# A change to a kernel

A Trainium2 kernel in Tile for eight cores. Each change is traced through the code before it is run; then its result is given, and at the end why.

## The inputs

From the reference program:

~~~python
kernel_name = 'mk_adj_preln_d2_adj_r2_ba2aaf'
~~~

The reference program's inputs, by name, type and shape, before any split over the cores:

~~~text
x: bfloat16 [32, 256, 128]
adj: bfloat16 [32, 256, 256]
L0_gnn_W: bfloat16 [128, 128]
L0_gnn_a: bfloat16 [256, 1]
L1_gnn_w_se: bfloat16 [3, 128]
L1_gnn_b_se: bfloat16 [3]
L1_gnn_conv1_w: bfloat16 [128, 128, 1]
L1_gnn_bn1_g: bfloat16 [128]
L1_gnn_bn1_b: bfloat16 [128]
L1_gnn_bn1_m: bfloat16 [128]
L1_gnn_bn1_v: bfloat16 [128]
L1_gnn_conv2_w: bfloat16 [128, 128, 17]
L1_gnn_bn2_g: bfloat16 [128]
L1_gnn_bn2_b: bfloat16 [128]
L1_gnn_bn2_m: bfloat16 [128]
L1_gnn_bn2_v: bfloat16 [128]
L1_gnn_w_msg: bfloat16 [128, 128]
L1_gnn_b_msg: bfloat16 [128]
L1_gnn_w_ih: bfloat16 [384, 256]
L1_gnn_b_ih: bfloat16 [384]
L1_gnn_w_hh: bfloat16 [384, 128]
L1_gnn_b_hh: bfloat16 [384]
~~~

## The kernel

This version passes the check below. Lines that stand in the diff are not repeated here, as marked.

~~~python
import concourse.tile as tile
from concourse import bass, mybir
from concourse.libnrt import (
    TRN2_NUM_CORES_PER_NODE,
    PhysicalAddress,
    get_dma_mask_from_physical,
    logical_to_physical_core_id,
)
BF = mybir.dt.bfloat16
F32 = mybir.dt.float32
ALU = mybir.AluOpType
ACTF = mybir.ActivationFunctionType
PE = mybir.EngineType.PE
POOL = mybir.EngineType.Pool
SP = mybir.EngineType.SP
EPS = 1e-5
CORES = 8
NB = 4
ROOT2 = 2.0 ** 0.5
# ... lines 20 to 25 stand in the diff
    x_v = ins["x"].rearrange("b (p t) f -> p b t f", t=2)
# ... lines 27 to 46 stand in the diff
        wih_sb = cp.tile([128, 3, 256], BF, name="wih_sb")
        whh_sb = cp.tile([128, 3, 128], BF, name="whh_sb")
        c2_sb = cp.tile([128, 128, 17], BF, name="c2_sb")
        vecs = cp.tile([32, 128], BF, name="vecs")
        bmsg = cp.tile([128, 128], BF, name="bmsg")
# ... lines 52 to 95 stand in the diff
        h1T = per_batch([128, 256], BF, "h1T")
# ... lines 97 to 189 stand in the diff
                else:
                    for t in range(2):
# ... lines 192 to 267 stand in the diff
                me = arm.logical % CORES
                base = arm.logical - me
                phys = [logical_to_physical_core_id(base + r, arm.node_id_4, trn_type="TRN2") for r in range(CORES)]
                masks = [get_dma_mask_from_physical(phys[r], phys[0]) for r in range(CORES)]
                to = PhysicalAddress.from_phys(phys[0], node_id=arm.node_id_4)
                if me:
                    for b in batches:
                        cc.remote_dma(recv[b][:, me], ot[b][:], remote_sem=cc.sems[b], pid=to.pnc,
                                      routing_id=to.rid, dma_engine_mask=masks[me])
                    continue
                if not started:
                    cc.wait_entry_barrier(synchronizes=[r[:] for r in recv])
                for b in batches:
                    Y.dma_start(out=out_v[b, :, 0], in_=ot[b][:].rearrange("p t f -> p (t f)"))
                for b in batches:
# ... lines 283 to 380 stand in the diff
~~~

## The check

Each version is built for the chip and then run in the instruction-level simulator with its race detector on. The run must end, and the outputs must be finite and agree with the reference within bounds. A version can fail by a data race, a semaphore race, a deadlock, NaN or inf, wrong values, a read of memory that it has not written, or a refusal by the build. The simulator fills memory that was never written with NaN and refuses most reads of bytes that still belong to an earlier tile. Tile gives a tile its slot at its first write; tiles of one tag take their slots in the order in which the code first writes them, while other ready work may be reordered; a deadlock over slots is found when the kernel is built.

## Change 1, to the kernel above

~~~diff
--- before.py
+++ after.py
@@ -20,6 +20,98 @@
 def input_shard_spec():
     ax = ("core_a", "core_b", "hbm")
     return {"x": (ax, None, None), "adj": (ax, None, None)}
+class Plan:
+    LAT = {"T": 190, "V": 150, "S": 150, "G": 90, "Y": 0}
+    BANKS = 8
+    def __init__(self):
+        self.ops = []
+        self.last_w = {}
+        self.readers = {}
+        self.arrival = {}
+    def op(self, eng, cost, r, w, fn, bias=0.0, ld=""):
+        i = len(self.ops)
+        after = max([self.arrival[k] for k in ld.split()], default=0.0)
+        r = " ".join([r] + ["ld_" + k for k in ld.split()])
+        preds = {}
+        for k in r.split():
+            if k in self.last_w:
+                preds[self.last_w[k]] = True
+            self.readers.setdefault(k, []).append(i)
+        for k in w.split():
+            for j in self.readers.get(k, []):
+                if j != i:
+                    preds.setdefault(j, True)
+            if k in self.last_w and self.last_w[k] != i:
+                preds[self.last_w[k]] = True
+            self.last_w[k] = i
+            self.readers[k] = []
+        banks = sorted({k for k in (r + " " + w).split() if k.startswith("#")})
+        self.ops.append(dict(i=i, e=eng, c=cost, p=[j for j in preds if j != i], fn=fn, banks=banks, bias=bias,
+                             after=after))
+    def order(self):
+        ops = self.ops
+        n = len(ops)
+        succ = [[] for _ in ops]
+        for o in ops:
+            for j in o["p"]:
+                succ[j].append(o["i"])
+        tail = [0.0] * n
+        for i in reversed(range(n)):
+            o = ops[i]
+            tail[i] = o["c"] + max([tail[j] + self.lat(o, ops[j]) for j in succ[i]], default=0.0)
+        left = [len(o["p"]) for o in ops]
+        ready = [o["after"] for o in ops]
+        uses = {}
+        for o in ops:
+            for k in o["banks"]:
+                uses[k] = uses.get(k, 0) + 1
+        held, freed = set(), []
+        free = {e: 0.0 for e in "TVSGY"}
+        cand = [i for i in range(n) if not left[i]]
+        res = []
+        bank_free = [0.0] * self.BANKS
+        ends = {}
+        while cand:
+            best = None
+            starts = {}
+            for i in cand:
+                o = ops[i]
+                st = max(ready[i], free[o["e"]])
+                new = [k for k in o["banks"] if k not in held]
+                if new:
+                    if len(new) > len(bank_free):
+                        continue
+                    st = max(st, sorted(bank_free)[len(new) - 1])
+                starts[i] = st
+            t0 = min(starts.values())
+            eng = min((starts[i], ops[i]["e"]) for i in starts)[1]
+            pick = max((i for i in starts if ops[i]["e"] == eng and starts[i] <= t0 + 1),
+                       key=lambda i: (tail[i] + ops[i]["bias"], -i))
+            o = ops[pick]
+            st = starts[pick]
+            end = st + o["c"]
+            free[o["e"]] = end
+            for k in o["banks"]:
+                if k not in held:
+                    held.add(k)
+                    bank_free.remove(min(bank_free))
+                ends[k] = max(ends.get(k, 0.0), end + self.LAT[o["e"]])
+                uses[k] -= 1
+                if not uses[k]:
+                    bank_free.append(ends[k])
+            cand.remove(pick)
+            res.append((st, pick))
+            for j in succ[pick]:
+                left[j] -= 1
+                ready[j] = max(ready[j], end + self.lat(o, ops[j]))
+                if not left[j]:
+                    cand.append(j)
+        assert len(res) == n, "no order fits the banks"
+        return [i for _, i in sorted(res, key=lambda x: x[0])], res
+    def lat(self, a, b):
+        if a["e"] == b["e"] and a["e"] in "TY":
+            return 0.0
+        return self.LAT[a["e"]]
 def kernel(tc: tile.TileContext, ins: dict, outs: list) -> None:
     nc = tc.nc
     out = outs[0]
@@ -27,20 +119,30 @@
     adj_v = ins["adj"].rearrange("b (p t) j -> p b t j", t=2)
     out_v = out.rearrange("(r b) (p t) f -> b p r (t f)", r=CORES, t=2)
     V, S, G, T, Y = nc.vector, nc.scalar, nc.gpsimd, nc.tensor, nc.sync
+    plan = Plan()
+    op = plan.op
     with (
         tc.sbuf_pool(name="const", bufs=1) as cp,
         tc.sbuf_pool(name="work", bufs=1) as wp,
         tc.psum_pool(name="ps", bufs=8) as pp,
     ):
-        def ps(name, dt=F32):
-            return pp.tile([128, 512 if dt == F32 else 1024], dt, name=name, tag="bank")
+        class Bank:
+            def __init__(self, name, dt=F32):
+                self.name, self.dt, self.tile = name, dt, None
+            @property
+            def t(self):
+                if self.tile is None:
+                    self.tile = pp.tile([128, 512 if self.dt == F32 else 1024], self.dt, name=self.name[1:], tag="bank")
+                return self.tile
         def per_batch(shape, dt, name):
             return [wp.tile(shape, dt, name=f"{name}{b}") for b in range(NB)]
         recv = per_batch([128, CORES, 2, 128], BF, "recv")
         cc_ctx = tc.collective(replica_groups=[list(range(CORES))], shared_outs=[r[:] for r in recv], sems=NB)
         cc = cc_ctx.__enter__()
-        x_sb = per_batch([128, 2, 128], BF, "x_sb")
-        adj_sb = per_batch([128, 2, 256], BF, "adj_sb")
+        x_all = wp.tile([128, NB, 2, 128], BF, name="x_all")
+        adj_all = wp.tile([128, NB, 2, 256], BF, name="adj_all")
+        x_sb = [x_all[:, b] for b in range(NB)]
+        adj_sb = [adj_all[:, b] for b in range(NB)]
         w_sb = cp.tile([128, 128], BF, name="w_sb")
         c1_sb = cp.tile([128, 128], BF, name="c1_sb")
         wm_sb = cp.tile([128, 128], BF, name="wm_sb")
@@ -52,44 +154,53 @@
         bse = cp.tile([128, 3], BF, name="bse")
         ident = cp.tile([128, 128], BF, name="ident")
         half_id = cp.tile([128, 128], BF, name="half_id")
-        ones = cp.tile([128, 128], BF, name="ones")
+        ones = cp.tile([128, 512], BF, name="ones")
         mhalf = cp.tile([128, 4], F32, name="mhalf")
         rows = {}
         for nm, k in (("b_ih", 3), ("b_hh", 3), ("bn1_g", 1), ("bn1_b", 1), ("bn1_m", 1), ("bn1_v", 1),
                       ("bn2_g", 1), ("bn2_b", 1), ("bn2_m", 1), ("bn2_v", 1), ("w_se", 3)):
             rows[nm] = (sum(k for _, k in rows.values()), k)
-        def load_vec(q, nm):
+        def load(q, cost, at, key, dst, src, r=""):
+            op(q, cost, r, "ld_" + key, lambda: {"Y": Y, "S": S, "G": G}[q].dma_start(out=dst, in_=src), bias=1e6)
+            plan.arrival[key] = at
+        def load_vec(q, cost, at, nm):
             r, k = rows[nm]
             src = ins["L1_gnn_" + nm]
-            q.dma_start(out=vecs[r:r + k, :], in_=src[:, :] if nm == "w_se" else src.rearrange("(g i) -> g i", g=k))
-        G.memset(vecs[:], 0.0)
-        G.memset(ones[:], 1.0)
-        G.affine_select(out=ident[:], in_=ones[:], compare_op=ALU.is_equal, fill=0.0,
-                        base=0, pattern=[[-1, 128]], channel_multiplier=1)
-        G.memset(mhalf[:], -0.5)
-        Y.dma_start(out=x_sb[0][:], in_=x_v[:, 0])
-        Y.dma_start(out=adj_sb[0][:], in_=adj_v[:, 0])
-        for b in range(1, NB):
-            Y.dma_start(out=x_sb[b][:], in_=x_v[:, b])
-            Y.dma_start(out=adj_sb[b][:], in_=adj_v[:, b])
-        Y.dma_start(out=w_sb[:], in_=ins["L0_gnn_W"][:, :])
-        Y.dma_start(out=c1_sb[:], in_=ins["L1_gnn_conv1_w"].rearrange("o i k -> o (i k)"))
-        Y.dma_start(out=wih_sb[:], in_=ins["L1_gnn_w_ih"].rearrange("(g o) i -> o g i", g=3))
-        Y.dma_start(out=whh_sb[:], in_=ins["L1_gnn_w_hh"].rearrange("(g o) i -> o g i", g=3))
-        for nm in ("bn2_g", "bn2_v", "bn2_m", "bn2_b", "bn1_g", "bn1_b"):
-            load_vec(S, nm)
-        S.dma_start(out=c2_sb[:], in_=ins["L1_gnn_conv2_w"][:, :, :])
-        for nm in ("bn1_m", "bn1_v", "w_se", "b_ih", "b_hh"):
-            load_vec(G, nm)
-        G.dma_start(out=wm_sb[:], in_=ins["L1_gnn_w_msg"][:, :])
-        G.dma_start(out=bmsg[:], in_=ins["L1_gnn_b_msg"].rearrange("(u f) -> u f", u=1).to_broadcast([128, 128]))
-        G.dma_start(out=bse[:], in_=ins["L1_gnn_b_se"].rearrange("(u f) -> u f", u=1).to_broadcast([128, 3]))
-        V.tensor_scalar(half_id[:], ident[:], 0.5, None, op0=ALU.mult)
+            load(q, cost, at, "v_" + nm, vecs[r:r + k, :], src[:, :] if nm == "w_se" else src.rearrange("(g i) -> g i", g=k), "vecs")
+        L = "L1_gnn_"
+        op("G", 100, "", "vecs", lambda: G.memset(vecs[:], 0.0), bias=2e6)
+        op("G", 300, "", "ones", lambda: G.memset(ones[:], 1.0), bias=2e6)
+        op("G", 200, "ones", "ident", lambda: G.affine_select(
+            out=ident[:], in_=ones[:, 0:128], compare_op=ALU.is_equal, fill=0.0, base=0, pattern=[[-1, 128]],
+            channel_multiplier=1), bias=2e6)
+        op("G", 60, "", "mhalf", lambda: G.memset(mhalf[:], -0.5), bias=2e6)
+        load("Y", 380, 2200, "x0", x_sb[0], x_v[:, 0])
+        load("Y", 380, 2800, "adj0", adj_sb[0], adj_v[:, 0])
+        load("Y", 380, 3200, "x1", x_sb[1], x_v[:, 1])
+        load("Y", 380, 3800, "adj1", adj_sb[1], adj_v[:, 1])
+        load("Y", 380, 4200, "w", w_sb[:], ins["L0_gnn_W"][:, :])
+        load("Y", 380, 4800, "x23", x_all[:, 2:4], x_v[:, 2:4])
+        load("Y", 380, 5500, "adj23", adj_all[:, 2:4], adj_v[:, 2:4])
+        load_vec("S", 400, 4000, "bn2_g")
+        load_vec("S", 400, 4000, "bn2_v")
+        load("S", 400, 7000, "c2", c2_sb[:], ins[L + "conv2_w"][:, :, :])
+        load("Y", 380, 7000, "c1", c1_sb[:], ins[L + "conv1_w"].rearrange("o i k -> o (i k)"))
+        for nm in ("bn2_m", "bn2_b", "bn1_g", "bn1_b", "bn1_m", "bn1_v", "w_se", "b_ih", "b_hh"):
+            load_vec("Y", 380, 8500, nm)
+        load("G", 500, 8500, "wm", wm_sb[:], ins[L + "w_msg"][:, :])
+        load("G", 500, 8500, "bse", bse[:], ins[L + "b_se"].rearrange("(u f) -> u f", u=1).to_broadcast([128, 3]))
+        load("G", 500, 8500, "bmsg", bmsg[:], ins[L + "b_msg"].rearrange("(u f) -> u f", u=1).to_broadcast([128, 128]))
+        load("Y", 380, 9500, "whh", whh_sb[:], ins[L + "w_hh"].rearrange("(g o) i -> o g i", g=3))
+        load("Y", 380, 10500, "wih", wih_sb[:], ins[L + "w_ih"].rearrange("(g o) i -> o g i", g=3))
+        op("V", 100, "ident", "half_id", lambda: V.tensor_scalar(half_id[:], ident[:], 0.5, None, op0=ALU.mult))
         adjT = per_batch([128, 2, 256], BF, "adjT")
         mskT = per_batch([128, 2, 256], BF, "mskT")
         zbc = per_batch([128, 256], BF, "zbc")
         rdeg = per_batch([128, 2], F32, "rdeg")
         zt = per_batch([128, 2], F32, "zt")
+        csum = per_batch([128, 1], F32, "csum")
+        gT = per_batch([128, 256], BF, "gT")
+        ex = per_batch([128, 2, 128], BF, "ex")
         h0 = per_batch([128, 2, 128], BF, "h0_")
         x1 = per_batch([128, 2, 128], BF, "x1_")
         h1p = per_batch([128, 2, 128], BF, "h1p")
@@ -97,93 +208,138 @@
         c1o = per_batch([128, 2, 136], BF, "c1o")
         xcv = per_batch([128, 256], BF, "xcv")
         uv = per_batch([128, 2, 132], BF, "uv")
+        sq3 = per_batch([128, 2, 3], F32, "sq3")
+        nq = per_batch([128, 2, 1], F32, "nq")
         uvT = per_batch([128, 2, 256], BF, "uvT")
         msg = per_batch([128, 2, 128], BF, "msg")
         aT = per_batch([128, 2, 256], BF, "aT")
         nmp = per_batch([128, 256], BF, "nmp")
+        rt = per_batch([128, 256], BF, "rt")
+        q_ = per_batch([128, 256], BF, "q")
+        zz = per_batch([128, 256], BF, "zz")
+        nn = per_batch([128, 256], BF, "nn")
+        dd = per_batch([128, 256], BF, "dd")
         ot = per_batch([128, 2, 128], BF, "ot")
-        def stats(src, b, tag):
-            st = wp.tile([128, 2, 6], F32, name=f"st{tag}{b}")
-            mv = wp.tile([128, 2, 2], F32, name=f"mv{tag}{b}")
-            rs = wp.tile([128, 2], F32, name=f"rs{tag}{b}")
-            for t in range(2):
-                V.bn_stats(st[:, t, :], src[:, t, :])
-            for t in range(2):
-                V.bn_aggr(mv[:, t, :], st[:, t, :])
-            V.tensor_scalar(rs[:], mv[:, :, 1], EPS, None, op0=ALU.add)
-            G.tensor_tensor(rs[:], rs[:], mhalf[:, 0:2], op=ALU.pow)
-            return mv, rs
+        st_ = {k: per_batch([128, 2, 6], F32, "st" + k) for k in "ab"}
+        mv_ = {k: per_batch([128, 2, 2], F32, "mv" + k) for k in "ab"}
+        rs_ = {k: per_batch([128, 2], F32, "rs" + k) for k in "ab"}
+        nb_ = per_batch([128, 2], F32, "nb")
+        cols = cp.tile([128, 32], F32, name="cols")
+        wse_t = cp.tile([128, 2, 3], BF, name="wse_t")
+        bn_s = cp.tile([128, 2], F32, name="bn_s")
+        bn_t = cp.tile([128, 2], F32, name="bn_t")
+        bn_b = cp.tile([128, 2], F32, name="bn_b")
+        brz = cp.tile([128, 2], F32, name="brz")
+        bhn = cp.tile([128, 1], F32, name="bhn")
+        bse2 = cp.tile([128, 2, 6], F32, name="bse2")
+        wT = cp.tile([128, 8, 128], BF, name="wT")
+        whT = cp.tile([128, 3, 128], BF, name="whT")
+        c2s = cp.tile([128, 128, 17], BF, name="c2s")
+        c2T = cp.tile([128, 17, 128], BF, name="c2T")
+        c1T, wmT = wT[:, 0, :], wT[:, 1, :]
+        ri, rh = rows["b_ih"][0], rows["b_hh"][0]
+        b_in = cols[:, ri + 2:ri + 3]
+        def wihT(g, c):
+            return wT[:, 2 + g * 2 + c, :]
+        def flat(a):
+            return a.rearrange("p a b -> p (a b)")
+        def mm(n):
+            return n / 2.1 + 4
+        def stats(src, b, k, key, ld=""):
+            st, mv, rs = st_[k][b], mv_[k][b], rs_[k][b]
+            for t in range(2):
+                op("V", 200, f"{key}{b}.{t}", f"st{k}{b}.{t}", lambda t=t: V.bn_stats(st[:, t, :], src[:, t, :]), ld=ld)
+            for t in range(2):
+                op("V", 75, f"st{k}{b}.{t}", f"mv{k}{b}.{t}", lambda t=t: V.bn_aggr(mv[:, t, :], st[:, t, :]))
+            op("V", 70, f"mv{k}{b}.0 mv{k}{b}.1", f"rs{k}{b}",
+               lambda: V.tensor_scalar(rs[:], mv[:, :, 1], EPS, None, op0=ALU.add))
+            op("G", 660, f"mhalf rs{k}{b}", f"rs{k}{b}", lambda: G.tensor_tensor(rs[:], rs[:], mhalf[:, 0:2], op=ALU.pow))
+        def norm1(b):
+            stats(x_sb[b], b, "a", "x", f"x{b}" if b < 2 else "x23")
+            mv, rs, nb = mv_["a"][b], rs_["a"][b], nb_[b]
+            op("V", 70, f"mva{b}.0 mva{b}.1 rsa{b}", f"nb{b}", lambda: V.scalar_tensor_tensor(
+                nb[:], mv[:, :, 0], -1.0, rs[:], op0=ALU.mult, op1=ALU.mult))
+            for t in range(2):
+                op("S", 385, f"nb{b} rsa{b}", f"h0{b}.{t}", lambda t=t: S.activation(
+                    h0[b][:, t, :], x_sb[b][:, t, :], ACTF.Relu, scale=rs[:, t:t + 1], bias=nb[:, t:t + 1]))
         def adjacency(b):
-            pa = ps("pa", BF)
+            ld = f"adj{b}" if b < 2 else "adj23"
+            pa = Bank(f"#pa{b}", BF)
             for s in range(2):
                 for t in range(2):
                     o = (s * 2 + t) * 128
-                    T.transpose(pa[:, o:o + 128], adj_sb[b][:, t, s::2], ident[:])
-            at = adjT[b][:].rearrange("p a b -> p (a b)")
+                    op("T", mm(128), "ident", f"{pa.name}", lambda s=s, t=t, o=o: T.transpose(
+                        pa.t[:, o:o + 128], adj_sb[b][:, t, s::2], ident[:]), ld=ld)
+            at_ = flat(adjT[b][:])
             if b == 0:
-                V.tensor_copy(at, pa[:, 0:512])
+                op("V", 330, pa.name, f"adjT{b}", lambda: V.tensor_copy(at_, pa.t[:, 0:512]))
             else:
-                S.copy(at, pa[:, 0:512])
-            V.tensor_scalar(mskT[b][:], adjT[b][:], 0.0, None, op0=ALU.is_gt)
-            pz = ps("pz")
+                op("S", 480, pa.name, f"adjT{b}", lambda: S.copy(at_, pa.t[:, 0:512]))
+            op("V", 200, f"adjT{b}", f"mskT{b}", lambda: V.tensor_scalar(mskT[b][:], adjT[b][:], 0.0, None, op0=ALU.is_gt))
+            pz = Bank(f"#pz{b}")
             for s in range(2):
-                T.matmul(pz[:, 0:256], lhsT=ones[:], rhs=mskT[b][:, s, :], start=(s == 0), stop=(s == 1))
-            S.activation(zbc[b][:], pz[:, 0:256], ACTF.Relu, scale=-1.0, bias=1.0)
-            pd = ps("pd")
-            for t in range(2):
+                op("T", mm(256), f"ones mskT{b}", pz.name, lambda s=s: T.matmul(
+                    pz.t[:, 0:256], lhsT=ones[:, 0:128], rhs=mskT[b][:, s, :], start=(s == 0), stop=(s == 1)))
+            op("S", 260, pz.name, f"zbc{b}", lambda: S.activation(zbc[b][:], pz.t[:, 0:256], ACTF.Relu, scale=-1.0, bias=1.0))
+            def degree():
+                for t in range(2):
+                    for s in range(2):
+                        T.matmul(pz.t[:, 256 + t:257 + t], lhsT=mskT[b][:, s, t * 128:(t + 1) * 128], rhs=ones[:, 0:1],
+                                 start=(s == 0), stop=(s == 1))
+            op("T", 100, f"ones mskT{b}", pz.name + "d " + pz.name, degree)
+            op("V", 70, pz.name + "d", f"zt{b}", lambda: V.tensor_scalar(
+                zt[b][:], pz.t[:, 256:258], 0.0, 256.0, op0=ALU.is_equal, op1=ALU.mult))
+            op("V", 70, pz.name + f"d zt{b}", f"zt{b}", lambda: V.tensor_tensor(
+                zt[b][:], zt[b][:], pz.t[:, 256:258], op=ALU.add))
+            op("V", 75, f"zt{b}", f"rdeg{b}", lambda: V.reciprocal(rdeg[b][:], zt[b][:]))
+        def attention(b):
+            pg = Bank(f"#pg{b}")
+            def colsum():
                 for s in range(2):
-                    T.matmul(pd[:, t:t + 1], lhsT=mskT[b][:, s, t * 128:(t + 1) * 128], rhs=ones[:, 0:1],
-                             start=(s == 0), stop=(s == 1))
-            V.tensor_scalar(zt[b][:], pd[:, 0:2], 0.0, 256.0, op0=ALU.is_equal, op1=ALU.mult)
-            V.tensor_tensor(zt[b][:], zt[b][:], pd[:, 0:2], op=ALU.add)
-            V.reciprocal(rdeg[b][:], zt[b][:])
-        def norm1(b):
-            mv, rs = stats(x_sb[b], b, "a")
-            nb = wp.tile([128, 2], F32, name=f"nb{b}")
-            V.scalar_tensor_tensor(nb[:], mv[:, :, 0], -1.0, rs[:], op0=ALU.mult, op1=ALU.mult)
-            for t in range(2):
-                S.activation(h0[b][:, t, :], x_sb[b][:, t, :], ACTF.Relu, scale=rs[:, t:t + 1], bias=nb[:, t:t + 1])
-        def attention(b):
-            pc = ps("pcs")
+                    T.matmul(pg.t[:, 256:257], lhsT=h0[b][:, s, :], rhs=ones[:, 0:1], start=(s == 0), stop=(s == 1))
+            op("T", 55, f"h0{b}.0 h0{b}.1 ones", pg.name + "c " + pg.name, colsum)
+            op("V", 70, pg.name + "c", f"csum{b}", lambda: V.tensor_copy(csum[b][:], pg.t[:, 256:257]))
             for s in range(2):
-                T.matmul(pc[:, 0:1], lhsT=h0[b][:, s, :], rhs=ones[:, 0:1], start=(s == 0), stop=(s == 1))
-            csum = wp.tile([128, 1], F32, name=f"csum{b}")
-            V.tensor_copy(csum[:], pc[:, 0:1])
-            pg = ps("pg")
-            for s in range(2):
-                T.matmul(pg[:, 0:256], lhsT=h0[b][:, s, :], rhs=mskT[b][:, s, :], start=(s == 0), stop=(s == 1))
-            gT = wp.tile([128, 256], BF, name=f"gT{b}")
-            V.scalar_tensor_tensor(gT[:], zbc[b][:], csum[:, 0:1], pg[:, 0:256], op0=ALU.mult, op1=ALU.add)
-            pu = ps("pu")
-            for t in range(2):
-                T.matmul(pu[:, t * 128:(t + 1) * 128], lhsT=gT[:, t * 128:(t + 1) * 128], rhs=w_sb[:],
-                         start=True, stop=True)
-            ex = wp.tile([128, 2, 128], BF, name=f"ex{b}")
-            for t in range(2):
-                S.activation(ex[:, t, :], pu[:, t * 128:(t + 1) * 128], ACTF.Exp, scale=rdeg[b][:, t:t + 1])
-            V.tensor_scalar(ex[:], ex[:], 1.0, -1.0, op0=ALU.min, op1=ALU.add)
-            for t in range(2):
-                V.scalar_tensor_tensor(x1[b][:, t, :], pu[:, t * 128:(t + 1) * 128], rdeg[b][:, t:t + 1],
-                                       ex[:, t, :], op0=ALU.mult, op1=ALU.max)
-            V.tensor_tensor(x1[b][:], x1[b][:], x_sb[b][:], op=ALU.add)
+                op("T", mm(256), f"h0{b}.{s} mskT{b}", pg.name, lambda s=s: T.matmul(
+                    pg.t[:, 0:256], lhsT=h0[b][:, s, :], rhs=mskT[b][:, s, :], start=(s == 0), stop=(s == 1)))
+            op("V", 400, f"zbc{b} csum{b} {pg.name}", f"gT{b}", lambda: V.scalar_tensor_tensor(
+                gT[b][:], zbc[b][:], csum[b][:, 0:1], pg.t[:, 0:256], op0=ALU.mult, op1=ALU.add))
+            pu = Bank(f"#pu{b}")
+            for t in range(2):
+                op("T", mm(128), f"gT{b}", f"{pu.name} {pu.name}.{t}", lambda t=t: T.matmul(
+                    pu.t[:, t * 128:(t + 1) * 128], lhsT=gT[b][:, t * 128:(t + 1) * 128], rhs=w_sb[:],
+                    start=True, stop=True), ld="w")
+            for t in range(2):
+                op("S", 250, f"{pu.name}.{t} {pu.name} rdeg{b}", f"ex{b}.{t}", lambda t=t: S.activation(
+                    ex[b][:, t, :], pu.t[:, t * 128:(t + 1) * 128], ACTF.Exp, scale=rdeg[b][:, t:t + 1]))
+            op("V", 140, "", f"ex{b}.0 ex{b}.1", lambda: V.tensor_scalar(ex[b][:], ex[b][:], 1.0, -1.0, op0=ALU.min, op1=ALU.add))
+            for t in range(2):
+                op("V", 265, f"{pu.name}.{t} {pu.name} ex{b}.{t} rdeg{b}", f"x1{b}.{t}", lambda t=t: V.scalar_tensor_tensor(
+                    x1[b][:, t, :], pu.t[:, t * 128:(t + 1) * 128], rdeg[b][:, t:t + 1],
+                    ex[b][:, t, :], op0=ALU.mult, op1=ALU.max))
+            op("V", 200, "", f"x1{b}.0 x1{b}.1", lambda: V.tensor_tensor(x1[b][:], x1[b][:], x_sb[b], op=ALU.add))
         def norm2(b):
-            mv, rs = stats(x1[b], b, "b")
-            for t in range(2):
-                V.tensor_scalar(h1p[b][:, t, :], x1[b][:, t, :], mv[:, t, 0:1], rs[:, t:t + 1],
-                                op0=ALU.subtract, op1=ALU.mult)
-            pt = ps("pt", BF)
-            for t in range(2):
-                T.transpose(pt[:, t * 128:(t + 1) * 128], h1p[b][:, t, :], ident[:])
-            V.tensor_scalar(h1T[b][:], pt[:, 0:256], 0.0, None, op0=ALU.max)
+            stats(x1[b], b, "b", "x1")
+            mv, rs = mv_["b"][b], rs_["b"][b]
+            pt = Bank(f"#pt{b}", BF)
+            for t in range(2):
+                op("V", 225, f"x1{b}.{t} mvb{b}.{t} rsb{b}", f"h1p{b}.{t}", lambda t=t: V.tensor_scalar(
+                    h1p[b][:, t, :], x1[b][:, t, :], mv[:, t, 0:1], rs[:, t:t + 1], op0=ALU.subtract, op1=ALU.mult))
+            for t in range(2):
+                op("T", mm(128), f"h1p{b}.{t}", pt.name, lambda t=t: T.transpose(
+                    pt.t[:, t * 128:(t + 1) * 128], h1p[b][:, t, :], ident[:]))
+            op("V", 200, pt.name, f"h1T{b}", lambda: V.tensor_scalar(h1T[b][:], pt.t[:, 0:256], 0.0, None, op0=ALU.max))
         def conv(b):
-            p1 = ps("p1")
-            T.matmul(p1[:, 0:256], lhsT=c1T, rhs=h1T[b][:], start=True, stop=True)
-            S.activation(c1o[b][:, :, 4:132], p1[:, 0:256].rearrange("p (a c) -> p a c", a=2), ACTF.Relu,
-                         scale=bn_s[:, 0:1], bias=bn_b[:, 0:1])
-            p2 = ps("p2")
-            p2v = p2[:, 0:256].rearrange("p (t q) -> p t q", t=2)
-            T.matmul(p2[:, 0:256], lhsT=ident[:], rhs=h1T[b][:], start=True, stop=False)
-            for k in range(17):
+            p1 = Bank(f"#p1{b}")
+            op("T", mm(256), f"wTc h1T{b}", p1.name, lambda: T.matmul(p1.t[:, 0:256], lhsT=c1T, rhs=h1T[b][:], start=True, stop=True))
+            op("S", 450, f"{p1.name} bn_s bn_b c1o{b}", f"c1o{b}", lambda: S.activation(
+                c1o[b][:, :, 4:132], p1.t[:, 0:256].rearrange("p (a c) -> p a c", a=2), ACTF.Relu,
+                scale=bn_s[:, 0:1], bias=bn_b[:, 0:1]))
+            p2 = Bank(f"#p2{b}")
+            op("T", mm(256), f"h1T{b} ident", p2.name, lambda: T.matmul(
+                p2.t[:, 0:256], lhsT=ident[:], rhs=h1T[b][:], start=True, stop=False))
+            def tap(k):
+                p2v = p2.t[:, 0:256].rearrange("p (t q) -> p t q", t=2)
                 if k % 2 == 0:
                     sh = 4 + (k - 8) // 2
                     T.matmul(p2v, lhsT=c2T[:, k, :], rhs=c1o[b][:, :, sh:sh + 128], start=False, stop=(k == 16))
@@ -192,76 +348,84 @@
                         sh = 4 + (t + k - 8 - (1 - t)) // 2
                         T.matmul(p2v[:, t, :], lhsT=c2T[:, k, :], rhs=c1o[b][:, 1 - t, sh:sh + 128],
                                  start=False, stop=False)
-            S.activation(xcv[b][:], p2[:, 0:256], ACTF.Relu, bias=bn_b[:, 1:2])
+            for k in range(17):
+                op("T", mm(256) + (4 if k % 2 else 0), f"c1o{b} c2T{k // 8}", p2.name, lambda k=k: tap(k), bias=-500)
+            op("S", 360, f"{p2.name} bn_b", f"xcv{b}", lambda: S.activation(xcv[b][:], p2.t[:, 0:256], ACTF.Relu, bias=bn_b[:, 1:2]))
         def similarity(b):
-            pS = ps("pS")
-            for t in range(2):
-                T.matmul(pS[:, t * 6:t * 6 + 6], lhsT=h1T[b][:, t * 128:(t + 1) * 128], rhs=wse_t[:].rearrange("p u k -> p (u k)"),
-                         start=True, stop=True)
-            V.scalar_tensor_tensor(uv[b][:, :, 0:6], pS[:, 0:12].rearrange("p (t k) -> p t k", t=2), ROOT2,
-                                   bse2[:], op0=ALU.mult, op1=ALU.add)
-            sq3 = wp.tile([128, 2, 3], F32, name=f"sq3{b}")
-            nq = wp.tile([128, 2, 1], F32, name=f"nq{b}")
-            V.scalar_tensor_tensor(sq3[:], uv[b][:, :, 0:3], -0.5, uv[b][:, :, 0:3], op0=ALU.mult, op1=ALU.mult)
-            V.tensor_reduce(out=nq[:, :, 0], in_=sq3[:], op=ALU.add, axis=mybir.AxisListType.X)
+            pS = Bank(f"#pS{b}")
+            def project():
+                for t in range(2):
+                    T.matmul(pS.t[:, t * 6:t * 6 + 6], lhsT=h1T[b][:, t * 128:(t + 1) * 128],
+                             rhs=wse_t[:].rearrange("p u k -> p (u k)"), start=True, stop=True)
+            op("T", 60, f"h1T{b} wse", pS.name, project)
+            op("V", 80, f"{pS.name} bse2 uv{b}", f"uv{b}", lambda: V.scalar_tensor_tensor(
+                uv[b][:, :, 0:6], pS.t[:, 0:12].rearrange("p (t k) -> p t k", t=2), ROOT2, bse2[:],
+                op0=ALU.mult, op1=ALU.add))
+            op("V", 70, f"uv{b}", f"sq3{b}", lambda: V.scalar_tensor_tensor(
+                sq3[b][:], uv[b][:, :, 0:3], -0.5, uv[b][:, :, 0:3], op0=ALU.mult, op1=ALU.mult))
+            op("V", 70, f"sq3{b}", f"nq{b}", lambda: V.tensor_reduce(
+                out=nq[b][:, :, 0], in_=sq3[b][:], op=ALU.add, axis=mybir.AxisListType.X))
             hi, lo = uv[b][:, :, 9:16:6], uv[b][:, :, 10:17:6]
-            nqb = nq[:].to_broadcast([128, 2, 2])
-            V.tensor_copy(hi, nqb)
-            V.tensor_tensor(lo, nqb, hi, op=ALU.subtract)
-            pT = ps("pT", BF)
+            nqb = nq[b][:].to_broadcast([128, 2, 2])
+            op("V", 70, f"nq{b}", f"uv{b}", lambda: V.tensor_copy(hi, nqb))
+            op("V", 70, f"nq{b}", f"uv{b}", lambda: V.tensor_tensor(lo, nqb, hi, op=ALU.subtract))
+            pT = Bank(f"#pT{b}", BF)
             for o in range(2):
                 for t in range(2):
-                    T.transpose(pT[:, (o * 2 + t) * 128:(o * 2 + t + 1) * 128], uv[b][:, t, o * 3:o * 3 + 128], ident[:])
-            V.tensor_copy(uvT[b][:].rearrange("p a b -> p (a b)"), pT[:, 0:512])
-            pm = ps("pm")
-            T.matmul(pm[:, 0:256], lhsT=ident[:], rhs=bmsg[:].rearrange("p (a f) -> p a f", a=1).to_broadcast([128, 2, 128]),
-                     start=True, stop=False)
-            for t in range(2):
-                T.matmul(pm[:, t * 128:(t + 1) * 128], lhsT=h1T[b][:, t * 128:(t + 1) * 128], rhs=wmT,
-                         start=False, stop=(t == 1))
-            S.activation(msg[b][:].rearrange("p a b -> p (a b)"), pm[:, 0:256], ACTF.Relu)
-            pe_ = ps("pe")
+                    op("T", mm(128), f"uv{b} ident", pT.name, lambda o=o, t=t: T.transpose(
+                        pT.t[:, (o * 2 + t) * 128:(o * 2 + t + 1) * 128], uv[b][:, t, o * 3:o * 3 + 128], ident[:]))
+            op("V", 330, pT.name, f"uvT{b}", lambda: V.tensor_copy(flat(uvT[b][:]), pT.t[:, 0:512]))
+            pm = Bank(f"#pm{b}")
+            op("T", mm(256), "ident", pm.name, lambda: T.matmul(
+                pm.t[:, 0:256], lhsT=ident[:], rhs=bmsg[:].rearrange("p (a f) -> p a f", a=1).to_broadcast([128, 2, 128]),
+                start=True, stop=False), ld="bmsg")
+            for t in range(2):
+                op("T", mm(128), f"h1T{b} wTc", pm.name, lambda t=t: T.matmul(
+                    pm.t[:, t * 128:(t + 1) * 128], lhsT=h1T[b][:, t * 128:(t + 1) * 128], rhs=wmT,
+                    start=False, stop=(t == 1)))
+            op("S", 260, pm.name, f"msg{b}", lambda: S.activation(flat(msg[b][:]), pm.t[:, 0:256], ACTF.Relu))
+            pe_ = Bank(f"#pe{b}")
             for s in range(2):
-                T.matmul(pe_[:, s * 256:(s + 1) * 256], lhsT=uvT[b][:, 0, s * 128:(s + 1) * 128], rhs=uvT[b][:, 1, :],
-                         start=True, stop=True)
-            S.activation(aT[b][:].rearrange("p a b -> p (a b)"), pe_[:], ACTF.Exp)
-            G.tensor_tensor(aT[b][:], aT[b][:], adjT[b][:], op=ALU.mult)
-            pn = ps("pn")
+                op("T", mm(256), f"uvT{b}", pe_.name, lambda s=s: T.matmul(
+                    pe_.t[:, s * 256:(s + 1) * 256], lhsT=uvT[b][:, 0, s * 128:(s + 1) * 128], rhs=uvT[b][:, 1, :],
+                    start=True, stop=True))
+            op("S", 480, pe_.name, f"aT{b}", lambda: S.activation(flat(aT[b][:]), pe_.t[:], ACTF.Exp))
+            op("G", 1110, f"adjT{b}", f"aT{b}", lambda: G.tensor_tensor(aT[b][:], aT[b][:], adjT[b][:], op=ALU.mult))
+            pn = Bank(f"#pn{b}")
             for s in range(2):
-                T.matmul(pn[:, 0:256], lhsT=msg[b][:, s, :], rhs=aT[b][:, s, :], start=(s == 0), stop=(s == 1))
-            S.copy(nmp[b][:], pn[:, 0:256])
+                op("T", mm(256), f"msg{b} aT{b}", pn.name, lambda s=s: T.matmul(
+                    pn.t[:, 0:256], lhsT=msg[b][:, s, :], rhs=aT[b][:, s, :], start=(s == 0), stop=(s == 1)))
+            op("S", 260, pn.name, f"nmp{b}", lambda: S.copy(nmp[b][:], pn.t[:, 0:256]))
         def gates(b):
             hT, xc, nm = h1T[b][:], xcv[b][:], nmp[b][:]
+            W, X, M, H = "wTi", f"xcv{b}", f"nmp{b}", f"h1T{b}"
             def gate(parts, name):
-                p = ps(name)
-                for i, (w, r) in enumerate(parts):
-                    T.matmul(p[:, 0:256], lhsT=w, rhs=r, start=(i == 0), stop=(i == len(parts) - 1))
-                return p[:, 0:256]
-            def buf(name):
-                return wp.tile([128, 256], BF, name=f"{name}{b}")
-            pr = gate([(whT[:, 0, :], hT), (wihT(0, 1), nm), (wihT(0, 0), xc)], "pr")
-            rt = buf("rt")
-            S.activation(rt[:], pr, ACTF.Tanh, scale=0.5, bias=brz[:, 0:1])
-            V.tensor_scalar(rt[:], rt[:], 1.0, None, op0=ALU.add)
-            pgn = gate([(whT[:, 2, :], hT)], "pgn")
-            q = buf("q")
-            V.scalar_tensor_tensor(q[:], pgn, bhn[:, 0:1], rt[:], op0=ALU.add, op1=ALU.mult)
-            pin = gate([(wihT(2, 1), nm), (wihT(2, 0), xc), (ident[:], q[:])], "pin")
-            pz2 = gate([(whT[:, 1, :], hT), (wihT(1, 1), nm), (wihT(1, 0), xc)], "pz2")
-            zz = buf("zz")
-            S.activation(zz[:], pz2, ACTF.Tanh, scale=0.5, bias=brz[:, 1:2])
-            nn = buf("nn")
-            S.activation(nn[:], pin, ACTF.Tanh, bias=b_in)
-            dd = buf("dd")
-            V.tensor_tensor(dd[:], hT, nn[:], op=ALU.subtract)
-            V.scalar_tensor_tensor(dd[:], zz[:], 1.0, dd[:], op0=ALU.add, op1=ALU.mult)
-            po = ps("po")
+                p = Bank(f"#{name}{b}")
+                for i, (w, r, k) in enumerate(parts):
+                    op("T", mm(256), k, p.name, lambda i=i, w=w, r=r: T.matmul(
+                        p.t[:, 0:256], lhsT=w, rhs=r, start=(i == 0), stop=(i == len(parts) - 1)))
+                return p
+            pr = gate([(whT[:, 0, :], hT, f"whT {H}"), (wihT(0, 1), nm, f"{W} {M}"), (wihT(0, 0), xc, f"{W} {X}")], "pr")
+            op("S", 360, f"{pr.name} brz", f"rt{b}", lambda: S.activation(rt[b][:], pr.t[:, 0:256], ACTF.Tanh, scale=0.5, bias=brz[:, 0:1]))
+            op("V", 140, "", f"rt{b}", lambda: V.tensor_scalar(rt[b][:], rt[b][:], 1.0, None, op0=ALU.add))
+            pgn = gate([(whT[:, 2, :], hT, f"whT {H}")], "pgn")
+            op("V", 400, f"{pgn.name} bhn rt{b}", f"q{b}", lambda: V.scalar_tensor_tensor(
+                q_[b][:], pgn.t[:, 0:256], bhn[:, 0:1], rt[b][:], op0=ALU.add, op1=ALU.mult))
+            pin = gate([(wihT(2, 1), nm, f"{W} {M}"), (wihT(2, 0), xc, f"{W} {X}"), (ident[:], q_[b][:], f"q{b}")], "pin")
+            pz2 = gate([(whT[:, 1, :], hT, f"whT {H}"), (wihT(1, 1), nm, f"{W} {M}"), (wihT(1, 0), xc, f"{W} {X}")], "py")
+            op("S", 360, f"{pz2.name} brz", f"zz{b}", lambda: S.activation(zz[b][:], pz2.t[:, 0:256], ACTF.Tanh, scale=0.5, bias=brz[:, 1:2]))
+            op("S", 360, f"{pin.name} cols", f"nn{b}", lambda: S.activation(nn[b][:], pin.t[:, 0:256], ACTF.Tanh, bias=b_in))
+            op("V", 200, f"{H} nn{b}", f"dd{b}", lambda: V.tensor_tensor(dd[b][:], hT, nn[b][:], op=ALU.subtract))
+            op("V", 340, f"zz{b}", f"dd{b}", lambda: V.scalar_tensor_tensor(dd[b][:], zz[b][:], 1.0, dd[b][:], op0=ALU.add, op1=ALU.mult))
+            po = Bank(f"#po{b}")
             for t in range(2):
                 sl = slice(t * 128, (t + 1) * 128)
-                T.matmul(po[:, sl], lhsT=nn[:, sl], rhs=ident[:], start=True, stop=False)
-                T.matmul(po[:, sl], lhsT=dd[:, sl], rhs=half_id[:], start=False, stop=True)
-            V.tensor_tensor(ot[b][:].rearrange("p a b -> p (a b)"), po[:, 0:256],
-                            x1[b][:].rearrange("p a b -> p (a b)"), op=ALU.add)
+                op("T", mm(128), f"nn{b} ident", po.name, lambda sl=sl: T.matmul(
+                    po.t[:, sl], lhsT=nn[b][:, sl], rhs=ident[:], start=True, stop=False))
+                op("T", mm(128), f"dd{b} half_id", po.name, lambda sl=sl: T.matmul(
+                    po.t[:, sl], lhsT=dd[b][:, sl], rhs=half_id[:], start=False, stop=True))
+            op("V", 340, f"{po.name} x1{b}.0 x1{b}.1", f"ot{b}", lambda: V.tensor_tensor(
+                flat(ot[b][:]), po.t[:, 0:256], flat(x1[b][:]), op=ALU.add))
         started = []
         def send(batches):
             for arm in tc.SwitchCoreId([POOL, SP], n=2 * TRN2_NUM_CORES_PER_NODE):
@@ -283,98 +447,75 @@
                     cc.wait_inc(cc.sems[b], sum(m.bit_count() for m in masks[1:]), acquire=[recv[b][:]])
                     Y.dma_start(out=out_v[b, :, 1:], in_=recv[b][:, 1:].rearrange("p r t f -> p r (t f)"))
             started.append(1)
-        cols = cp.tile([128, 32], F32, name="cols")
-        wse_t = cp.tile([128, 2, 3], BF, name="wse_t")
-        bn_s = cp.tile([128, 2], F32, name="bn_s")
-        bn_t = cp.tile([128, 2], F32, name="bn_t")
-        bn_b = cp.tile([128, 2], F32, name="bn_b")
-        brz = cp.tile([128, 2], F32, name="brz")
-        bhn = cp.tile([128, 1], F32, name="bhn")
-        bse2 = cp.tile([128, 2, 6], F32, name="bse2")
-        wT = cp.tile([128, 8, 128], BF, name="wT")
-        whT = cp.tile([128, 3, 128], BF, name="whT")
-        c2s = cp.tile([128, 128, 17], BF, name="c2s")
-        c2T = cp.tile([128, 17, 128], BF, name="c2T")
-        c1T, wmT = wT[:, 0, :], wT[:, 1, :]
-        ri, rh = rows["b_ih"][0], rows["b_hh"][0]
-        b_in = cols[:, ri + 2:ri + 3]
-        def wihT(g, c):
-            return wT[:, 2 + g * 2 + c, :]
         def columns():
-            pv = ps("pv", BF)
-            T.transpose(pv[:, 0:32], vecs[:, :], ident[0:32, 0:32])
-            V.tensor_copy(cols[:], pv[:, 0:32])
+            pv = Bank("#pv", BF)
+            op("T", 50, "ident vecs", pv.name, lambda: T.transpose(pv.t[:, 0:32], vecs[:, :], ident[0:32, 0:32]), ld=" ".join("v_" + n for n in rows))
+            op("V", 100, pv.name, "cols", lambda: V.tensor_copy(cols[:], pv.t[:, 0:32]))
             g0 = rows["bn1_g"][0]
             def bn(k):
                 return cols[:, g0 + k:g0 + k + 5:4]
-            V.tensor_scalar(bn_s[:], bn(3), EPS, None, op0=ALU.add)
-            G.tensor_tensor(bn_s[:], bn_s[:], mhalf[:, 0:2], op=ALU.pow)
-            V.tensor_tensor(bn_s[:], bn_s[:], bn(0), op=ALU.mult)
-            V.tensor_tensor(bn_t[:], bn_s[:], bn(2), op=ALU.mult)
-            V.tensor_tensor(bn_b[:], bn(1), bn_t[:], op=ALU.subtract)
-            V.tensor_scalar(c2s[:], c2_sb[:], bn_s[:, 1:2], None, op0=ALU.mult)
+            op("V", 70, "cols", "bn_s", lambda: V.tensor_scalar(bn_s[:], bn(3), EPS, None, op0=ALU.add))
+            op("G", 660, "mhalf bn_s", "bn_s", lambda: G.tensor_tensor(bn_s[:], bn_s[:], mhalf[:, 0:2], op=ALU.pow))
+            op("V", 70, "bn_s cols", "bn_s", lambda: V.tensor_tensor(bn_s[:], bn_s[:], bn(0), op=ALU.mult))
+            op("V", 700, "bn_s", "c2s", lambda: V.tensor_scalar(c2s[:], c2_sb[:], bn_s[:, 1:2], None, op0=ALU.mult), ld="c2")
+            op("V", 70, "bn_s cols", "bn_t", lambda: V.tensor_tensor(bn_t[:], bn_s[:], bn(2), op=ALU.mult))
+            op("V", 70, "bn_t cols", "bn_b", lambda: V.tensor_tensor(bn_b[:], bn(1), bn_t[:], op=ALU.subtract))
             r0 = rows["w_se"][0]
-            V.tensor_copy(wse_t[:], cols[:, r0:r0 + 3].rearrange("p (u k) -> p u k", u=1).to_broadcast([128, 2, 3]))
-            V.tensor_tensor(brz[:], cols[:, ri:ri + 2], cols[:, rh:rh + 2], op=ALU.add)
-            V.tensor_scalar(brz[:], brz[:], 0.5, None, op0=ALU.mult)
-            V.tensor_scalar(bhn[:], cols[:, rh + 2:rh + 3], 0.5, None, op0=ALU.mult)
-            V.tensor_scalar(bse2[:].rearrange("p t (u k) -> p (t u) k", u=2), bse[:].rearrange("p (u k) -> p u k", u=1).to_broadcast([128, 4, 3]), ROOT2, None, op0=ALU.mult)
+            op("V", 70, "cols", "wse", lambda: V.tensor_copy(
+                wse_t[:], cols[:, r0:r0 + 3].rearrange("p (u k) -> p u k", u=1).to_broadcast([128, 2, 3])))
+            op("V", 70, "cols", "brz", lambda: V.tensor_tensor(brz[:], cols[:, ri:ri + 2], cols[:, rh:rh + 2], op=ALU.add))
+            op("V", 70, "", "brz", lambda: V.tensor_scalar(brz[:], brz[:], 0.5, None, op0=ALU.mult))
+            op("V", 70, "cols", "bhn", lambda: V.tensor_scalar(bhn[:], cols[:, rh + 2:rh + 3], 0.5, None, op0=ALU.mult))
+            op("V", 70, "", "bse2", lambda: V.tensor_scalar(
+                bse2[:].rearrange("p t (u k) -> p (t u) k", u=2),
+                bse[:].rearrange("p (u k) -> p u k", u=1).to_broadcast([128, 4, 3]), ROOT2, None, op0=ALU.mult),
+               ld="bse")
         def weights_conv():
             for q in range(3):
                 n = 8 if q < 2 else 1
-                pc = ps("pc", BF)
+                pc = Bank(f"#pc{q}", BF)
                 for k in range(n):
-                    T.transpose(pc[:, k * 128:(k + 1) * 128], c2s[:, :, q * 8 + k], ident[:])
-                S.copy(c2T[:, q * 8:q * 8 + n, :].rearrange("p a b -> p (a b)"), pc[:, 0:n * 128])
+                    op("T", mm(128), "c2s ident", pc.name, lambda k=k, pc=pc, q=q: T.transpose(
+                        pc.t[:, k * 128:(k + 1) * 128], c2s[:, :, q * 8 + k], ident[:]))
+                op("S", 900 if n > 1 else 160, pc.name, f"c2T{q}", lambda n=n, pc=pc, q=q: S.copy(
+                    flat(c2T[:, q * 8:q * 8 + n, :]), pc.t[:, 0:n * 128]))
         def weights_rest():
-            pw = ps("pw", BF)
-            T.transpose(pw[:, 0:128], c1_sb[:], ident[:])
-            T.transpose(pw[:, 128:256], wm_sb[:], ident[:])
+            pw = Bank("#pw", BF)
+            op("T", mm(128), "ident", pw.name, lambda: T.transpose(pw.t[:, 0:128], c1_sb[:], ident[:]), ld="c1")
+            op("T", mm(128), "ident", pw.name, lambda: T.transpose(pw.t[:, 128:256], wm_sb[:], ident[:]), ld="wm")
+            op("S", 260, pw.name, "wTc", lambda: S.copy(flat(wT[:, 0:2, :]), pw.t[:, 0:256]))
+            py = Bank("#pwi", BF)
             for g in range(3):
                 for c in range(2):
-                    k = 2 + g * 2 + c
-                    T.transpose(pw[:, k * 128:(k + 1) * 128], wih_sb[:, g, c * 128:(c + 1) * 128], ident[:])
-            S.copy(wT[:].rearrange("p a b -> p (a b)"), pw[:])
-            ph = ps("ph")
+                    k = g * 2 + c
+                    op("T", mm(128), "ident", py.name, lambda g=g, c=c, k=k: T.transpose(
+                        py.t[:, k * 128:(k + 1) * 128], wih_sb[:, g, c * 128:(c + 1) * 128], ident[:]), ld="wih")
+            op("S", 700, py.name, "wTi", lambda: S.copy(flat(wT[:, 2:8, :]), py.t[:, 0:768]))
+            ph = Bank("#ph")
             for g in range(3):
-                T.matmul(ph[:, g * 128:(g + 1) * 128], lhsT=whh_sb[:, g, :], rhs=(half_id if g == 2 else ident)[:],
-                         start=True, stop=True)
-            S.copy(whT[:].rearrange("p a b -> p (a b)"), ph[:, 0:384])
-        for b in range(NB):
-            G.memset(c1o[b][:], 0.0)
-            G.memset(uv[b][:], 0.0)
-            G.memset(uv[b][:, :, 12:14], 1.0)
-        norm1(0)
-        adjacency(0)
-        attention(0)
-        norm1(1)
-        adjacency(1)
-        norm2(0)
+                op("T", mm(128), "ident half_id", ph.name, lambda g=g: T.matmul(
+                    ph.t[:, g * 128:(g + 1) * 128], lhsT=whh_sb[:, g, :], rhs=(half_id if g == 2 else ident)[:],
+                    start=True, stop=True), ld="whh")
+            op("S", 370, ph.name, "whT", lambda: S.copy(flat(whT[:]), ph.t[:, 0:384]))
+        def prepare(b):
+            op("G", 260, "", f"c1o{b}", lambda: G.memset(c1o[b][:], 0.0))
+            op("G", 260, "", f"uv{b}", lambda: G.memset(uv[b][:], 0.0))
+            op("G", 40, "", f"uv{b}", lambda: G.memset(uv[b][:, :, 12:14], 1.0))
         columns()
         weights_rest()
         weights_conv()
-        attention(1)
-        norm2(1)
-        for b in range(2, NB):
+        for b in range(NB):
+            prepare(b)
             norm1(b)
             adjacency(b)
-        conv(0)
-        similarity(0)
-        attention(2)
-        norm2(2)
-        conv(1)
-        similarity(1)
-        attention(3)
-        norm2(3)
-        gates(0)
-        conv(2)
-        similarity(2)
-        similarity(3)
-        gates(1)
-        send([0, 1])
-        conv(3)
-        gates(2)
-        send([2])
-        gates(3)
-        send([3])
+            attention(b)
+            norm2(b)
+            conv(b)
+            similarity(b)
+            gates(b)
+            op("G", 300, f"ot{b}", f"sent sent{b}", lambda b=b: send([b]))
+        order, res = plan.order()
+        with tc.manual_schedule():
+            for i in order:
+                plan.ops[i]["fn"]()
         cc_ctx.__exit__(None, None, None)
~~~

### Trace

1. Hunks in order.
 - `Plan`: records operations with string keys for reads and writes, and later list-schedules them. It touches no memory.
 - Pool helpers: `ps` becomes `Bank`, whose `t` calls `pp.tile(..., tag="bank")` at first use. Four x and adj tiles become `x_all` [128,4,2,128] and `adj_all` [128,4,2,256].
 - Loads become ops with `ld_` keys; batches 2 and 3 load together; `ones` grows to 512 columns.
 - Scratch tiles move to the top; `stats` and `norm1` are rewritten.
 - The degree sums move into `pz` columns 256:258, and the column sums into `pg` column 256.
 - `conv`, `similarity` and `gates` become ops. `pw` splits into `pw` and `pwi`.
 - Tail: ops are emitted in `plan.order()` under `tc.manual_schedule()`, and `send` takes one batch each.

2. Does the emitted order respect dependences? `res` is sorted by start. A successor has `ready[j] = max(ready[j], end + lat)`, every cost is positive and every latency is at least 0, so a successor starts strictly after its predecessor. RAW, WAR and WAW edges come from `last_w` and `readers`. Tile then draws the semaphores from real accesses in that emission order, so what remains to test is a missing key.

3. Loads. `load` writes `ld_key`, and `op` turns each `ld` word into a read of `ld_`+word. The vector loads pass `"vecs"` as `r`, so they follow the memset. `columns` waits on `v_`+n for all rows: 11 names. S loads `bn2_g` and `bn2_v`, Y loads nine more, 11 in total. `w`, `c1`, `c2`, `wm`, `bse`, `bmsg`, `whh` and `wih` each appear in an `ld=` at their first reader.

 x for b=0 and 1 uses `x{b}`; for b=2 and 3, `x23`. The destination `x_all[:, 2:4]` is [128,2,2,128], and so is the source. The later `h0` and `x1` reads of `x_sb` descend from stats that waited on the load.

4. Key collisions? Norm1 of b=1 reads `x1.0`; `x1[b=0]` is written under `x10.0`. They are distinct. Gate bank `py` gives `#py0`, distinct from `#pz0`; `#pgn0` differs from `#pg0`. No two keys merge.

5. In-place ops with empty `r`: the clamp writes `ex{b}.0 ex{b}.1`, and `last_w` gives both Exp ops. The residual add writes both `x1` keys and follows both max ops. The second `brz`, `rt` and `dd` writes follow the first by WAW. `uv`: memset 0, memset 1 on 12:14, columns 0:6, sums, `hi`, then `lo`, chained under `uv{b}`, `sq3{b}` and `nq{b}`; the transposes read afterwards. `c1o` lists its own key as a read, so it follows the memset.

6. Closures. Loop lambdas bind `t=t`, `s=s`, `k=k`, and `pc=pc, q=q` in the three-trip loop. `p` in `gate` and `pz` are local to one call. `degree` and `project` run at emission with their own loops. First trip and last trip take their own values.

7. Shared PSUM banks. `pz` 0:256 is finished and read by `zbc` before `degree` writes, since `degree` writes `#pz{b}`. Its `start` clears bits over the bank but not data, as the Trainium skill's PSUM page says, and columns 0:256 are already consumed. In `pg`, the group in 0:256 opens after column 256 is complete. `csum` may be emitted on either side of that start; the value remains, since only bits are cleared. V reading the bank while T writes it is a same-bank pair inside one tile, which Tile serializes. The taps in `p2` chain through `#p2{b}` from `start=True` to k=16.

8. Operand legality: GpSimd still handles only SBUF (`pow`, `aT` times `adjT`, memsets). `pwi` uses 768 bf16 columns of 1024; `pe_` uses 512 fp32; each is one bank. The TensorE outputs are fp32 matmuls or bf16 transposes. Dtypes are unchanged.

9. Slots. Live banks in the plan: a newcomer starts no earlier than the freed bank's `ends`, so sorted starts never have more than 8 live. Names such as `#pz0d`, `#pg0c` and `#pu0.1` also start with `#` and are counted as extra banks. The real tile count is therefore lower than modelled, which errs on the safe side for emission. Each tile's first write then finds a slot whose earlier accessors were all emitted before it. Slots come from a free pool.

10. Can the planner itself jam? Several banks open early: `pm{b}` needs only `ident` and `bmsg` (after 8500), while its release needs `h1T{b}`. `pr`, `pgn` and `py` open on `whT` and `h1T`, and wait for `nmp`. Hoarding of the form `pm2 pm3 pr0 pgn0 py0 pr1 pgn1 py1` would be eight with `pn0` still wanting one. Then `starts` is empty and `min(starts.values())` raises at build.

 Whether it is reached depends on timing: `h1T1` must come before `pn0` opens, which follows a G multiply of 1110. `pu1` needs two modelled banks and then a third, which delays batch 1. When banks are scarce, the longer `tail` wins among equal starts, which favours `pS0`, `pT0` and `pe0`. Rough sums put `h1T0` no earlier than about 11000 and `pn0` no earlier than about 15900; `h1T1` may fall on either side. The greedy run is too long to complete by hand, so this remains open.

11. Sends. Each op writes `sent`, so emission is 0, 1, 2, 3 and `started` is empty only at the first. Semaphore `cc.sems[b]` stays one per batch. On core 0, Pool and SP may sit in `wait_inc`; the other cores' sends do not depend on core 0's work beyond the entry barrier. No cycle appears.

12. Weighing. Data order, keys, closures and PSUM groups close. The riskiest new access is the lazily taken bank, closed at emission by `st = max(st, sorted(bank_free)[len(new) - 1])`. The one open danger is a jammed plan, which would surface as a build refusal. No line proves it is reached. The forecast is a pass with real doubt.

Verdict before the run: it passes the check (chance of passing: 62 in 100).

### Result

The version passed the check.

## Why change 1 passed

A near version read memory that it had not written, or went out of bounds:

~~~text
concourse.bass_interp.WorkerFailure: Worker process crashed during simulation: 1 (exit code 1), 2 (exit code 1), 3 (exit code 1), 4 (exit code 1), 5 (exit code 1), 6 (exit code 1), 7 (exit code 1), 8 (exit code 1)
Worker 1 raised RuntimeError: Attempt to read data for sbuf tensor x_all_110 (id: 10) accessed memory that's uninitialized
(The other workers' errors are in this exception's `raised`, and on stderr.)
~~~

From that version to this one (the hunks that bear on the fault; 10 others are left out):

~~~diff
--- before.py
+++ after.py
@@ -28,6 +28,9 @@
         self.last_w = {}
         self.readers = {}
-    def op(self, eng, cost, r, w, fn, bias=0.0, after=0.0):
+        self.arrival = {}
+    def op(self, eng, cost, r, w, fn, bias=0.0, ld=""):
         i = len(self.ops)
+        after = max([self.arrival[k] for k in ld.split()], default=0.0)
+        r = " ".join([r] + ["ld_" + k for k in ld.split()])
         preds = {}
         for k in r.split():
@@ -158,12 +161,11 @@
                       ("bn2_g", 1), ("bn2_b", 1), ("bn2_m", 1), ("bn2_v", 1), ("w_se", 3)):
             rows[nm] = (sum(k for _, k in rows.values()), k)
-        def load(q, cost, at, key, dst, src):
-            op(q, cost, "", "ld_" + key, lambda: {"Y": Y, "S": S, "G": G}[q].dma_start(out=dst, in_=src), bias=1e6)
-            arrive.append((key, at))
+        def load(q, cost, at, key, dst, src, r=""):
+            op(q, cost, r, "ld_" + key, lambda: {"Y": Y, "S": S, "G": G}[q].dma_start(out=dst, in_=src), bias=1e6)
+            plan.arrival[key] = at
         def load_vec(q, cost, at, nm):
             r, k = rows[nm]
             src = ins["L1_gnn_" + nm]
-            load(q, cost, at, "v_" + nm, vecs[r:r + k, :], src[:, :] if nm == "w_se" else src.rearrange("(g i) -> g i", g=k))
-        arrive = []
+            load(q, cost, at, "v_" + nm, vecs[r:r + k, :], src[:, :] if nm == "w_se" else src.rearrange("(g i) -> g i", g=k), "vecs")
         L = "L1_gnn_"
         op("G", 100, "", "vecs", lambda: G.memset(vecs[:], 0.0), bias=2e6)
@@ -247,8 +246,8 @@
         def mm(n):
             return n / 2.1 + 4
-        def stats(src, b, k, key, after=0.0):
+        def stats(src, b, k, key, ld=""):
             st, mv, rs = st_[k][b], mv_[k][b], rs_[k][b]
             for t in range(2):
-                op("V", 200, f"{key}{b}.{t}", f"st{k}{b}.{t}", lambda t=t: V.bn_stats(st[:, t, :], src[:, t, :]), after=after)
+                op("V", 200, f"{key}{b}.{t}", f"st{k}{b}.{t}", lambda t=t: V.bn_stats(st[:, t, :], src[:, t, :]), ld=ld)
             for t in range(2):
                 op("V", 75, f"st{k}{b}.{t}", f"mv{k}{b}.{t}", lambda t=t: V.bn_aggr(mv[:, t, :], st[:, t, :]))
@@ -257,6 +256,5 @@
             op("G", 660, f"mhalf rs{k}{b}", f"rs{k}{b}", lambda: G.tensor_tensor(rs[:], rs[:], mhalf[:, 0:2], op=ALU.pow))
         def norm1(b):
-            after = at(f"x{b}" if b < 2 else "x23")
-            stats(x_sb[b], b, "a", f"ld_x", after)
+            stats(x_sb[b], b, "a", "x", f"x{b}" if b < 2 else "x23")
             mv, rs, nb = mv_["a"][b], rs_["a"][b], nb_[b]
             op("V", 70, f"mva{b}.0 mva{b}.1 rsa{b}", f"nb{b}", lambda: V.scalar_tensor_tensor(
@@ -452,6 +450,5 @@
         def columns():
             pv = Bank("#pv", BF)
-            vk = " ".join("ld_v_" + n for n in rows) + " ident vecs"
-            op("T", 50, vk, pv.name, lambda: T.transpose(pv.t[:, 0:32], vecs[:, :], ident[0:32, 0:32]), after=8500)
+            op("T", 50, "ident vecs", pv.name, lambda: T.transpose(pv.t[:, 0:32], vecs[:, :], ident[0:32, 0:32]), ld=" ".join("v_" + n for n in rows))
             op("V", 100, pv.name, "cols", lambda: V.tensor_copy(cols[:], pv.t[:, 0:32]))
             g0 = rows["bn1_g"][0]
~~~

Under `with tc.manual_schedule()` the loop over `order` emits operations in the planner's order, so a load must be emitted before its reader. This rule comes from the code and the near version's message. The near version broke it at `stats` on `x_sb`.

Here `r = " ".join([r] + ["ld_" + k for k in ld.split()])` turns `ld="x0"` into a read of `ld_x0`, the key that `load` writes, so `last_w` gives an edge. The successor cannot start before the load's modelled end, and `sorted(res, ...)` keeps that order.

The near version passed `f"ld_x"` as key, so `stats` read `ld_x0.0`, which nothing writes. `after` was only a time. The counts below assume that the left-out hunks keep the loads' order, queues and costs and add no reader of the x loads. With no successor, x0's `tail` was 380. The nine vector loads on Y did have a reader, through `vk`, hence longer tails and the same bias of 1e6. They went first: 9 × 380 = 3420. So x0's load started no earlier than 3420, since any other load on Y with a reader would also go first, while `bn_stats` could start at 2200. By the same count x1 loaded no earlier than 4180 against 3200, and x23 no earlier than 5320 against 4800. The message names `x_all_110` as uninitialized but no reader; `bn_stats` is likely.

The added `"vecs"` read likewise makes the memset-to-load order an edge.

On a chip. No chip run of this version is shown, and a pass in the simulator leaves that open.

The trace in hindsight. Steps 2 and 3 together decided it: the `ld_` edge, then starts that follow edges. Step 12 gave the riskiest place to the lazy bank instead, and the trace never asked what happens when a load has no reader.

Step 9, "The real tile count is therefore lower than modelled", is false: it is at most the modelled count. Ordinary banks count once, and after `#pz0` is released `#pz0d` alone stands for the same tile.

Step 11, "Pool and SP may sit in `wait_inc`", is false: `cc.wait_inc` as written executes nothing and holds no engine; the later `Y.dma_start` reading `recv[b]` waits for the count.

The pass settles step 10's doubt: the plan completed, so neither the empty `min` nor the assert stopped this build. Step 10's times were estimates.

To carry over. When a planner decides emission order, match each reader's dependence key, character by character, with the key its load writes; an arrival estimate such as `after` makes no edge.
